# A change to a kernel

A Trainium2 kernel in raw Bass. Each change is traced through the code before it is run; then its result is given, and at the end why.

## The inputs

From the reference program:

~~~python
kernel_name = 'mk_seq_preln_d1_jaxref_r2_f092b4'
_drawn_inputs = setup_inputs
def setup_inputs(seed: int=0):
    np.random.seed(seed)
    _w = jnp.asarray
    def _L0_attn_setup():
        import jax, jax.numpy as jnp
        import numpy as np
        import math
        B, L, D, N = (8, 2048, 512, 16)
        key = jax.random.key(seed)
        k1, k2, k3, k4, k5, k6 = jax.random.split(key, 6)
        return {'x': jax.random.normal(k1, (B, L, D), dtype=jnp.float32), 'delta': jax.random.normal(k2, (D, N, 1), dtype=jnp.float32), 'alpha': jax.random.normal(k3, (D, N, 1), dtype=jnp.float32), 'beta': jax.random.normal(k4, (D, N, 1), dtype=jnp.float32), 'gamma': jax.random.normal(k5, (D, N), dtype=jnp.float32), 'omega': jax.random.normal(k6, (D,), dtype=jnp.float32)}
    _L0_attn_in = _L0_attn_setup()
    def _L0_ffn_setup():
        import jax, jax.numpy as jnp
        import numpy as np
        SL, BS, HS = (1024, 4, 512)
        FF = 2048
        E, RANK, TOPK = (8, 64, 2)
        key = jax.random.key(seed)
        ks = jax.random.split(key, 7)
        s = 0.02
        return {'x': jax.random.normal(ks[0], (SL, BS, HS), jnp.float32), 'expert_weights': jax.random.uniform(ks[1], (SL * BS, TOPK), jnp.float32), 'expert_indices': jax.random.randint(ks[2], (SL * BS, TOPK), 0, E).astype(jnp.int32), 'w1_A': jax.random.normal(ks[3], (E * RANK, HS), jnp.float32) * s, 'w1_B': jax.random.normal(ks[4], (E * RANK, FF), jnp.float32) * s, 'w2_A': jax.random.normal(ks[5], (E * RANK, FF), jnp.float32) * s, 'w2_B': jax.random.normal(ks[6], (E * RANK, HS), jnp.float32) * s}
    _L0_ffn_in = _L0_ffn_setup()
    _d = {'L0_attn_x': _L0_attn_in['x'], 'L0_attn_delta': _L0_attn_in['delta'], 'L0_attn_alpha': _L0_attn_in['alpha'], 'L0_attn_beta': _L0_attn_in['beta'], 'L0_attn_gamma': _L0_attn_in['gamma'], 'L0_attn_omega': _L0_attn_in['omega'], 'L0_ffn_expert_weights': _L0_ffn_in['expert_weights'], 'L0_ffn_expert_indices': _L0_ffn_in['expert_indices'], 'L0_ffn_w1_A': _L0_ffn_in['w1_A'], 'L0_ffn_w1_B': _L0_ffn_in['w1_B'], 'L0_ffn_w2_A': _L0_ffn_in['w2_A'], 'L0_ffn_w2_B': _L0_ffn_in['w2_B']}
    _x0 = _d['L0_attn_x']
    _d['L0_attn_x'] = jax.random.normal(jax.random.fold_in(jax.random.key(seed), 1), (8, 4096, 512), dtype=_x0.dtype)
    del _x0
    return _d
def setup_inputs(seed=0):
    import zlib
    import numpy as np
    out = dict(_drawn_inputs(seed))
    spreads = {}
    factors = {'L0_ffn_expert_weights': 8.0,
     'L0_ffn_w1_A': 8.0,
     'L0_ffn_w1_B': 8.0,
     'L0_ffn_w2_A': 8.0,
     'L0_ffn_w2_B': 8.0}
    for name, (base, spread) in spreads.items():
        noise = np.random.default_rng([zlib.crc32(name.encode()), seed]).standard_normal(out[name].shape)
        drawn = base * np.exp(spread * noise) if base else spread * noise
        out[name] = jnp.asarray(drawn.astype(out[name].dtype))
    for name, factor in factors.items():
        out[name] = (out[name] * factor).astype(out[name].dtype)
    return out
~~~

## The kernel

This version passes the check below. Parts that the changes do not touch are left out, as marked.

~~~python
from contextlib import ExitStack
import concourse.bass as bass
from concourse import mybir
F32 = mybir.dt.float32
I32 = mybir.dt.int32
ALU = mybir.AluOpType
ACT = mybir.ActivationFunctionType
AX_X = mybir.AxisListType.X
P = 128
FAR = 1e36
TINY = 1e-30
EPS = 1e-5
def wait(eng, sem, value):
    if isinstance(value, int) and value <= 0:
        return
    eng.wait_ge(sem, value)
# ... lines 17 to 20 left out
def hold(eng, sem, value, met):
    now(eng, value)
    eng.wait_ge(met, 1)
    wait(eng, sem, value)
def build(nc, x, delta, alpha, beta, gamma, omega, ew, ei, w1a, w1b, w2a, w2b, out, ei_experts=8):
    B, L, D = x.shape
    N = gamma.shape[1]
    CH = L // P
    HB = P // CH
    NH = B // HB
    DG = D // P
    R = B * CH
    UC = P // N
    NU = D // UC
    UT = P // UC
    KD = 2 * UC
    NK = D // KD
    SB = KD // 2
    BT = UT // 2
    NT = NH * DG
    NB = NT * BT
    QB = UC // 2
    CR = 2 * P
    LR = 4
    LBUF = 4
    TB = 4
    NL = P // LR
    LR2 = 4
    PIECES = 16
    PR = P // PIECES
    YP = CH // PR
    ZR = P // 4
    assert UC == 8 and NH == 2 and HB * NH == B and NL % LBUF == 0
    E = ei_experts
    RANK = w1a.shape[0] // E
    T = ei.shape[0]
    TK = ei.shape[1]
    FF = w1b.shape[1]
    ER = E * RANK
    KC = D // P
    FC = FF // P
    TT = T // P
    SQ = 4
    NSEND = TK * TT
    QT = 2 * P
    NQ = (T * TK + E * (QT - 1)) // QT
    NSC = NQ * QT // P
    SL = NQ * QT
# ... lines 69 to 75 left out
    o_rows = out.rearrange("b (c s) d -> s (b c) d", s=P)
    o_tok = out.rearrange("b l d -> (b l) d")
    ctx = ExitStack()
    with ctx:
        def sb(name, shape, dt=F32):
            return ctx.enter_context(nc.sbuf_tensor(name, shape, dt))
        def sem(name):
            return ctx.enter_context(nc.semaphore(name))
        taps_d = nc.dram_tensor("taps_d", [NK, SB, P + ZR, 2], F32).ap()
        decay_d = nc.dram_tensor("decay_d", [NK, P, N, KD], F32).ap()
        y_d = nc.dram_tensor("y_d", [T + 1, D], F32).ap()
# ... lines 87 to 92 left out
        cen = sb("cen", [P, 2, UC, P])
# ... lines 94 to 105 left out
        ident = sb("ident", [P, P])
        own = sb("own", [P, UC])
# ... lines 108 to 112 left out
        cen_row = cen[:].rearrange("p k d r -> p (k d r)")
        xn_row = xn[:].rearrange("p k d r -> p (k d r)")
        par = cen_row[0:NU, 0:8 * P].rearrange("p (a b) -> p a b", a=8)
        zero = xn_row[:, D + 2 * NQ * E:D + 2 * NQ * E + 4 * ZR].rearrange("p (a z) -> p a z", a=2)
        o = D + 2 * NQ * E + 4 * ZR
        slot_init = xn_row[0:NSC, o:o + 2 * P].rearrange("c (p w) -> c p w", w=2)
        assert o + 2 * P <= 2 * UC * P
# ... lines 120 to 134 stand in the diff
        o += LR2 * D
# ... lines 136 to 142 stand in the diff
        tok_x = wide[:].rearrange("p (k h d) -> p k h d", k=2, h=2)
        turned_taps = wide[0:SB // 2, :].rearrange("p (h k i d) -> p h k i d", h=TB, k=2, d=2)
        taps_in = wide[:].rearrange("p (s m) -> p s m", s=SB)
        w1bs = wb_row[:, KC * ER:].rearrange("p (k f) -> p k f", k=2)
        act_h = cen_row.rearrange("p (k f t) -> p k f t", k=2, t=QT)
        tok_t = xn_row[:, 0:KC * QT].rearrange("p (c t) -> p c t", c=KC)
        w2as = xn_row[:, KC * QT:KC * QT + FC * RANK].rearrange("p (f r) -> p f r", f=FC)
        w1as = dk[:, 0, :].rearrange("p (c r) -> p c r", c=KC)
        route_a = carry[:].rearrange("p k c -> p (k c)")[:, 4 * D:4 * D + QT]
        route_o = carry[:].rearrange("p k c -> p (k c)")[:, 0:4 * D].rearrange("p (k h d) -> p k h d", k=2, h=2)
        route_y = chunk_s[:, 0, :]
        assert 4 * D + QT <= 2 * (UC + 1) * P
        carry_row = carry[:].rearrange("p k c -> p (k c)")
        hot = carry_row[:, 0:3 * E * TT].rearrange("p (k e j) -> p k e j", k=3, e=E)
        o = 3 * E * TT
        rank_in = carry_row[:, o:o + E * TT].rearrange("p (e j) -> p e j", e=E)
        o += E * TT
        tmp_e = carry_row[:, o:o + E * TT].rearrange("p (e j) -> p e j", e=E)
        o += E * TT
        e_of = carry_row[:, o:o + E * TT].rearrange("p (e j) -> p e j", e=E)
        o += E * TT
# ... lines 164 to 189 left out
        pick_s = sb("pick_s", [P, 4], I32)
# ... lines 191 to 194 left out
        ps = ctx.enter_context(nc.psum_tensor("ps", [P, 8, 512], F32))
# ... lines 196 to 211 left out
        s_load2 = [sem(f"s_load2{k}") for k in range(LR2)]
        s_free2 = sem("s_free2")
# ... lines 214 to 220 left out
        s_xn = sem("s_xn")
# ... lines 222 to 225 left out
        s_ca = sem("s_ca")
        s_st = sem("s_st")
        s_pe = sem("s_pe")
# ... lines 229 to 235 stand in the diff
        s_rt = sem("s_rt")
        s_rp = sem("s_rp")
        s_slot0 = sem("s_slot0")
# ... lines 239 to 241 left out
        s_wl = sem("s_wl")
        s_wt = sem("s_wt")
        s_wc = sem("s_wc")
# ... lines 245 to 267 left out
        s_pk = sem("s_pk")
        s_s = [sem(f"s_s{k}") for k in range(4)]
        NCONST = 30
# ... lines 271 to 281 stand in the diff
            return xb_row[:, bass.ds(row, P), bass.ds(col, UC)]
        def over_tiles(eng, tile, after_rows=None):
            tile(0, 0, True, False)
            tile(1, 1, False, True)
            tile(2, 0, False, True)
            with eng.Fori(2, TT // 2 + 1) as p:
# ... lines 288 to 290 left out
                after_rows()
            with eng.Fori(TT // 2 + 1, (NQ - 1) // 2) as p:
                tile(p * 2 - 1, 1, False, False)
# ... lines 294 to 301 stand in the diff
            at = q if isinstance(q, int) else eng.snap(q)
            return eng.value_load(t_e[0:1, bass.ds(at, 1)], min_val=0, max_val=E - 1)
        def over_blocks(eng, g, step):
            step(g * NK, True, False)
            with eng.Fori(g * NK + 1, (g + 1) * NK - 1) as i:
# ... lines 307 to 313 stand in the diff
            def const(ins):
                nonlocal n
                n += 1
                ins.then_inc(s_const, 1)
                pool.wait_ge(s_const, n)
            const(pool.memset(om[:], 0.0))
            const(pool.memset(ident[:], 1.0))
            const(pool.affine_select(out=ident[:], in_=ident[:], compare_op=ALU.is_equal, fill=0.0,
                                     base=0, pattern=[[-1, P]], channel_multiplier=1))
            const(pool.memset(own[:], 1.0))
            const(pool.affine_select(out=own[:], in_=own[:], compare_op=ALU.is_ge, fill=0.0,
                                     base=0, pattern=[[-N, UC]], channel_multiplier=1))
            const(pool.affine_select(out=own[:], in_=own[:], compare_op=ALU.is_ge, fill=0.0,
                                     base=N - 1, pattern=[[N, UC]], channel_multiplier=-1))
# ... lines 328 to 333 left out
            const(pool.tensor_tensor(half[:], own[:, 0:2], own[:, 2:4], ALU.add))
            const(pool.tensor_tensor(half[:], half[:], own[:, 4:6], ALU.add))
# ... lines 336 to 362 left out
            def keep(n):
                pool.wait_ge(s_load[n % LBUF], 16 * (n // LBUF + 1))
                pool.tensor_copy(xb_row[:, n * LR:(n + 1) * LR, :], loadbuf[:, n % LBUF, :, 0:P]).then_inc(s_keep, 1)
            def send(c):
# ... lines 367 to 370 left out
                pool.indirect_dma_start(
                    out=slot_d, out_offset=bass.IndirectOffsetOnAxis(ap=pos_col[:, c:c + 1], axis=0),
                    in_=row_col[:, 2 * c:2 * c + 2], in_offset=None,
                    bounds_check=SL - 1, oob_is_err=False).then_inc(s_scat[c % SQ], 16)
# ... lines 375 to 383 left out
            assert NSEND - NK <= sent <= NSEND
            def place_decays(i):
                h = i % 2
                if not isinstance(i, int):
                    h = pool.snap(h)
                dst = near[:, bass.ds(h, 1)].rearrange("p h s z n -> p (h s) z n")[:, :, 0:3:2, :]
                src = dk[:, bass.ds(h, 1)].rearrange("p h (n s d) -> p (h s) d n", s=SB, d=2)
                wait(pool, s_loc, 2 * (i - 1))
                wait(pool, s_dk, 16 * (i + 1))
                pool.tensor_copy(dst, src).then_inc(s_wd, 1)
            def scatter(q, k):
                at = q * 2 if isinstance(q, int) else pool.snap(q * 2)
                for h in range(2):
                    wait(pool, s_s[2 * (1 - k) + h], 16 * ((q + 1) // 2))
                pool.tensor_copy(pick_s[:, 2 * k:2 * k + 2], slot_s[:, bass.ds(at, 2)]).then_inc(s_pk, 1)
                hold(pool, s_pk, q + 1, s_const)
# ... lines 400 to 408 stand in the diff
                        u = 2 * i + k
# ... lines 410 to 416 stand in the diff
                            scatter(NQ - 1, 0)
                        if k == 0:
                            place_decays(i)
# ... lines 420 to 424 left out
                if g == 0:
                    for i in range(NK):
                        centre(i, i == 0, i == NK - 1)
# ... lines 428 to 432 left out
            def gather(q, k):
                at = q * 2 if isinstance(q, int) else pool.snap(q * 2)
# ... lines 435 to 437 left out
                pool.tensor_copy(pick_g[:, 2 * k:2 * k + 2], slot_g[:, bass.ds(at, 2)]).then_inc(s_pg, 1)
                hold(pool, s_pg, q + 1, s_const)
                for h in range(2):
                    pool.indirect_dma_start(
                        out=tok_x[:, k, h, :], out_offset=None, in_=y_d,
                        in_offset=bass.IndirectOffsetOnAxis(ap=pick_g[:, 2 * k + h:2 * k + h + 1], axis=0),
                        bounds_check=T, oob_is_err=False).then_inc(s_g[2 * k + h], 16)
            def stage_up(q, e):
                col = pool.snap(e * RANK)
                wait(pool, s_a, q)
                pool.tensor_copy(w1as, w1at[:, :, bass.ds(col, RANK)]).then_inc(s_w1, 1)
            def stage_down(q, e, b):
                col = pool.snap(e * RANK)
                wait(pool, s_dn, 4 * (q - 1) + b + 1)
                dst = w2as.rearrange("p (h f) r -> p h f r", h=2)[:, :, 2 * b:2 * b + 2, :]
                src = w2at[:, :, bass.ds(col, RANK)].rearrange("p (h f) r -> p h f r", h=2)[:, :, 2 * b:2 * b + 2, :]
                pool.tensor_copy(dst, src).then_inc(s_w2, 1)
            def tile(q, k, first, rows):
                if is_in(q, NQ - 2):
                    gather(q + 2, k)
                if is_in(q, NQ - 1):
                    e = expert(pool, q + 1)
                    stage_up(q + 1, e)
                    stage_down(q + 1, e, 0)
                else:
                    pool.wait_ge(s_w1, NQ)
                    clear(0)
# ... lines 465 to 472 stand in the diff
                        stage_down(q + 1, e, b)
            pool.wait_ge(s_sf, 4)
            pool.wait_ge(s_first, 16 * YP * DG)
            pool.wait_ge(s_yz, 16)
# ... lines 477 to 487 stand in the diff
            pool.wait_ge(s_dn, 4 * NQ)
            pool.wait_ge(s_dv, 2 * DV_STATS)
            centres(1)
# ... lines 491 to 497 stand in the diff
                    r0, row, d0 = piece(g, t, j, per)
                    if stored is not None:
                        y_done, o_done = stored(j)
                        wait(sp, s_first, y_done)
                        wait(sp, s_out, o_done)
                    sp.dma_start(xb_row[:, bass.ds(r0, per), :], x_rows[:, bass.ds(row, per), bass.ds(d0, P)])\
                      .then_inc(s_x, 16)
            y_rows = y_d[0:T].rearrange("(c s) d -> s c d", s=P)
            def stored(g, t):
                def until(j):
                    if g == 1:
                        return 0, 16 * (PIECES - YP) * (DG - 1) + 16 * PIECES * (t - DG) + 16 * (j + 1)
                    if j < YP:
                        return 16 * YP * t + 16 * (j + 1), 0
                    return 0, 16 * (PIECES - YP) * t + 16 * (j + 1 - YP)
                return until
            def store_tile(g, t, pieces):
                for j in pieces:
                    r0, row, d0 = piece(g, t, j)
                    if g == 0 and j < YP:
                        sp.dma_start(y_rows[:, j * PR:(j + 1) * PR, bass.ds(d0, P)],
                                     xb_row[:, bass.ds(r0, PR), :]).then_inc(s_first, 16)
                    else:
                        sp.dma_start(o_rows[:, bass.ds(row, PR), bass.ds(d0, P)],
                                     xb_row[:, bass.ds(r0, PR), :]).then_inc(s_out, 16)
            for j, a in enumerate((delta, alpha, beta)):
                sp.dma_start(par[:, j, :], a.rearrange("(u d) n o -> u (d n o)", d=UC)).then_inc(s_par, 16)
            sp.dma_start(par[:, 3, :], gamma.rearrange("(u d) n -> u (d n)", d=UC)).then_inc(s_par, 16)
# ... lines 526 to 533 left out
            sp.dma_start(y_d[T:T + 1].rearrange("a (p z) -> (a p) z", z=4 * ZR),
                         zero[0:D // (4 * ZR)].rearrange("p a z -> p (a z)")).then_inc(s_yz, 16)
            sp.dma_start(taps_d.rearrange("k s i d -> (k s) i d")[:, P:P + ZR, :]
                         .rearrange("(a p) i d -> p a (i d)", p=P), zero).then_inc(s_tab, 16)
            with sp.Fori(1, NL // LBUF) as q:
                for k in range(LBUF):
                    at = sp.snap(q * (LBUF * LR) + k * LR)
# ... lines 541 to 544 left out
                    sp.dma_start(loadbuf[:, k], x_rows[:, bass.ds(at, LR), :])\
# ... lines 546 to 548 left out
            for k in range(TB):
                sp.wait_ge(s_tapd[k], 16 * (NK // TB))
            sp.wait_ge(s_dec, 16 * NK)
            def load_weights(i, h):
                kb = i % NK if isinstance(i, int) else sp.snap(i % NK)
                row = taps_d[bass.ds(kb, 1)].rearrange("k s i d -> k (s i d)")
                dec = decay_d[bass.ds(kb, 1)].rearrange("k s n d -> (k s) (n d)")
                turned, placed = 2 * (i - 1), i - 1
                kept = 16 * i
                now(sp, turned, placed, kept)
                wait(sp, s_rev, turned)
                src = bass.AP(row.tensor, row.offset, [[2, ZR], [2 * (P + ZR), SB], [1, 2 * P]])
                sp.dma_start(taps_in[h * ZR:(h + 1) * ZR], src).then_inc(s_w[h], 16)
# ... lines 562 to 569 stand in the diff
                        load_weights(t * BT + b + 1, (b + 1) % 2)
                    if b == 1 and not first:
                        wait(sp, s_ev, UT * t)
                    for j in range(2 * PIECES * (b - 1) // (BT - 1), 2 * PIECES * b // (BT - 1)):
                        if first and 0 <= j < PIECES:
                            load_tile(g, t + 1, [j])
                        elif not first and 0 <= j < PIECES:
# ... lines 577 to 588 stand in the diff
                    load_weights(0, 0)
                tile(g, t0, True, False)
                with sp.Fori(t0 + 1, t0 + DG - 1) as t:
# ... lines 592 to 597 stand in the diff
            sp.wait_ge(s_ev, UT * DG)
            store_tile(0, DG - 1, range(YP))
            def up_load(q, k):
                row = sp.snap(expert(sp, q) * RANK)
                wait(sp, s_up, 4 * (q - 1))
# ... lines 603 to 632 stand in the diff
            sp.wait_ge(s_a, NQ)
            load_weights(NK, 0)
            load_weights(NK + 1, 1)
            sp.wait_ge(s_dv, 2 * DV_STATS)
            sp.wait_ge(s_wo, 2 * NQ)
            tiles(1)
            sp.wait_ge(s_ev, UT * NT)
            store_tile(1, NT - 1, range(PIECES))
            for k in range(2):
# ... lines 642 to 648 stand in the diff
            act.wait_ge(s_par, 64)
            act.activation(par[:, 4, :], par[:, 0, :], ACT.Sigmoid).then_inc(s_prep, 1)
            act.activation(par[:, 5, :], par[:, 1, :], ACT.Sigmoid).then_inc(s_prep, 1)
            act.wait_ge(s_prep, 4)
# ... lines 653 to 660 left out
            def table_copied(i):
# ... lines 662 to 664 left out
                act.activation(turned_taps[:, i % TB].rearrange("p k i d -> p k d i"),
                               ps[0:SB // 2, 4 * h, :].rearrange("p (k d i) -> p k d i", k=2, d=2), ACT.Copy)
                act.activation(decays[:, i].rearrange("p n d -> p d n"),
                               ps[:, 4 * h + 1, 0:2 * P].rearrange("p (d n) -> p d n", n=N), ACT.Copy).then_inc(s_cp, 1)
# ... lines 669 to 689 left out
            def steps(i, h, first, final):
                for k in range(2):
# ... lines 692 to 700 left out
                    act.activation(shift_s[:, k, :, 1:CH],
                                   ps[:, QB * k, 2 * P:3 * P]
                                   .rearrange("p (b c) -> p b c", b=HB)[:, :, 0:CH - 1],
                                   ACT.Copy, scale=coef[:, bass.ds(col, 1)]).then_inc(s_sh, 1)
# ... lines 705 to 712 left out
            def reverse(i, k, h):
                dst = wb[:, h, k * QB:(k + 1) * QB]
                src = taps_in[h * ZR:(h + 1) * ZR, k * QB:(k + 1) * QB].rearrange("p s (m d) -> p s d m", d=2)[:, :, :, ::-1]
                wait(act, s_w[h], 16 * (i // 2 + 1))
                wait(act, s_loc, 2 * (i - 1))
                act.activation(dst[0:ZR], src, ACT.Copy)
                act.activation(dst[ZR:2 * ZR, :, :, ZR:P], src[:, :, :, 0:P - ZR], ACT.Copy).then_inc(s_rev, 1)
            def lower(i, k, h):
                taps = wb[:, h, k * QB:(k + 1) * QB]
                wait(act, s_rev, 2 * i + k + 1)
                act.activation(taps[2 * ZR:P, :, :, 2 * ZR:P], taps[0:2 * ZR, :, :, 0:2 * ZR], ACT.Copy)\
                   .then_inc(s_low, 1)
            def reversed_first(g):
                if g == 1:
                    act.wait_ge(s_wz, 2)
                for k in range(2):
                    reverse(g * NK, k, 0)
                lower(g * NK, 0, 0)
            def over_parities(g):
                steps(g * NK, 0, True, False)
                with act.Fori(g * NK // 2, (g + 1) * NK // 2 - 1) as p:
                    steps(p * 2 + 1, 1, False, False)
                    steps(p * 2 + 2, 0, False, False)
                steps((g + 1) * NK - 1, 1, False, True)
# ... lines 737 to 748 stand in the diff
                    act.activation(tok_t[:, 2 * h:2 * h + 2, :].rearrange("p c t -> p (c t)"), ps[:, 6 + h, :],
                                   ACT.Copy)\
                       .then_inc(s_xt, 1)
            def deviation(q, k):
                wait(act, s_tv, 2 * q + 2)
                act.activation(tstd[:, k, :], tmean[:, k, :, 1], ACT.Sqrt, bias=eps[:, 0:1]).then_inc(s_ts, 1)
            def gelu_table():
                act.activation(spare[:], eps[:], ACT.Gelu)
            def load2(n, i):
# ... lines 758 to 764 stand in the diff
                for b in range(4):
                    wait(act, s_up, 4 * q + b + 1)
                    wait(act, s_dn, 4 * q + b - 1)
                    act.activation(act_h[:, b % 2].rearrange("p f t -> p (f t)"),
# ... lines 769 to 776 stand in the diff
                        turned(q + 1)
# ... lines 778 to 787 stand in the diff
            over_tiles(act, tile, lambda: deviations(1))
            reversed_first(1)
            for k in range(2):
                for h in range(2):
                    act.wait_ge(s_s[2 * k + h], 16 * ((NQ + 1 - k) // 2))
            over_parities(1)
        @block.vector
        def _(dve):
            stats1 = wb_row[:, KC * ER:KC * ER + 6 * P].rearrange("p (r f) -> p r f", f=6)
            def row_stats(q):
                for k in range(LBUF):
                    wait(dve, s_load[k], 16 * (q + 1))
                    for r in range(LR):
                        at = q * (LBUF * LR) + k * LR + r
                        if not isinstance(q, int):
                            at = dve.snap(at)
                        ins = dve.bn_stats(stats1[:, bass.ds(at, 1), :].rearrange("p a b -> p (a b)"),
                                           loadbuf[:, k, r, :])
                    ins.then_inc(s_free, 1)
            def row_stats_rest():
                with dve.Fori(1, NL // LBUF) as q:
                    row_stats(q)
                dve.wait_ge(s_free, NL)
# ... lines 811 to 818 stand in the diff
                    nonlocal n
                    n += 1
                    ins.then_inc(s_dv, 1)
# ... lines 822 to 824 left out
                chain(dve.tensor_tensor(m, st[:, 1, :], st[:, 4, :], ALU.add))
# ... lines 826 to 828 left out
                chain(dve.tensor_scalar(r, r, D / 4.0, None, ALU.mult))
                chain(dve.tensor_tensor(r, r, st[:, 2, :], ALU.add))
                chain(dve.tensor_tensor(r, r, st[:, 5, :], ALU.add))
                chain(dve.tensor_scalar(v, r, 1.0 / D, None, ALU.mult))
                dve.wait_ge(s_std, g + 1)
                chain(dve.reciprocal(r, r))
                assert n == (g + 1) * DV_STATS
# ... lines 836 to 838 left out
            dve.tensor_scalar(par[:, 6, :], par[:, 6, :], -1.0, 1.0, ALU.mult, ALU.add).then_inc(s_prep, 1)
# ... lines 840 to 847 left out
            dve.tensor_copy(rate[:], ps[:, 2, 0:NU]).then_inc(s_prep, 1)
            dve.tensor_copy(coef[:], ps[:, 2, NU:2 * NU]).then_inc(s_prep, 1)
            dve.wait_ge(s_const, NCONST)
            dve.wait_ge(s_prep, 11)
            dve.tensor_tensor(own_coef, own[:][:, None, :].to_broadcast([P, NU, UC]),
                              coef[:][:, :, None].to_broadcast([P, NU, UC]), ALU.mult).then_inc(s_own, 1)
            def routing():
                n = 0
                def rt(ins):
                    nonlocal n
                    n += 1
                    ins.then_inc(s_rt, 1)
# ... lines 860 to 896 left out
                rt(dve.tensor_tensor(rowf[:, 0, :, 1], rowf[:, 0, :, 1], small_w[:], ALU.add))
                rt(dve.tensor_scalar(flag[:], flag[:], float(NOWHERE), None, ALU.mult))
                rt(dve.tensor_tensor(posf[:, 1, :], posf[:, 1, :], flag[:], ALU.add))
                rt(dve.tensor_copy(posi[:], posf[:]))
                rt(dve.tensor_tensor(t_le, small[0:1, 3, :][:, None, :].to_broadcast([1, NQ, E]), t_of,
                                     ALU.is_le))
                rt(dve.tensor_reduce(t_ef[:], t_le, AX_X, ALU.add))
                rt(dve.tensor_scalar(t_ef[:], t_ef[:], float(E - 1), None, ALU.min))
                rt(dve.tensor_copy(t_e[:], t_ef[:]))
                assert n == NROUTE, n
# ... lines 907 to 912 left out
            def stage(g, i, k):
                u = 2 * i + k
                wait(dve, s_loc, u - 1)
                wait(dve, s_cen, u + 1)
# ... lines 917 to 925 stand in the diff
                                  .rearrange("p b (d r) -> p r b d", d=2), ALU.add).then_inc(s_ev, 1)
            def steps(g, i, first, final):
                for k in range(2):
                    u = 2 * i + k
                    if not (final and k == 1):
                        stage(g, i if k == 0 else i + 1, 1 - k)
                    wait(dve, s_sh, u + 1)
                    wait(dve, s_ca, u + 1)
                    wait(dve, s_pe, QB * (u - 1))
                    dve.tensor_tensor_scan(state[:, k, :], carry[:, k, CR:CR + P],
# ... lines 936 to 944 stand in the diff
            dve.wait_ge(s_sf, 1)
            dve.tensor_copy(slot_s[:], ps[:, 4, 0:NSC]).then_inc(s_sf, 1)
            dve.tensor_scalar(slot_g[:], ps[:, 4, 0:NSC], float(T), None, ALU.min).then_inc(s_sf, 1)
            dve.tensor_copy(slot_w[:], ps[:, 4, NSC:2 * NSC]).then_inc(s_sf, 1)
            dve.wait_ge(s_sf, 4)
            def token_stats(q, k):
                for h in range(2):
                    wait(dve, s_g[2 * k + h], 16 * (q // 2 + 1))
                    dve.bn_stats(tstat[:, k, h, :], tok_x[:, k, h, :]).then_inc(s_ch, 1)
# ... lines 954 to 964 left out
            def rank_in_half(q):
                wait(dve, s_a, q + 1)
                for h in range(2):
                    for m in range(2):
                        dve.tensor_copy(route_a[m * RANK:(m + 1) * RANK, h * P:(h + 1) * P],
                                        ps[h * RANK:(h + 1) * RANK, 5, 0:P]).then_inc(s_at, 1)
            def rank_out(q):
                wait(dve, s_dn, 4 * (q + 1))
                dve.tensor_copy(route_y, ps[:, 4, 0:P]).then_inc(s_yt, 1)
            def weigh(q, k, h):
                col = 2 * q + h
                col = col if isinstance(col, int) else dve.snap(col)
                wait(dve, s_s[2 * k + h], 16 * (q // 2))
                wait(dve, s_wo, 2 * (q + 1))
                dve.tensor_scalar(route_o[:, k, h, :], ps[:, 6 + h, :], slot_w[:, bass.ds(col, 1)], None, ALU.mult)\
                   .then_inc(s_ys, 1)
            def stage_out(q):
                col = dve.snap(expert(dve, q) * D)
                wait(dve, s_wo, 2 * q)
                dve.tensor_copy(w2bs, w2bd[:, bass.ds(col, D)]).then_inc(s_w3, 1)
            def tile(q, k, first, rows):
                if not first:
                    rank_out(q - 1)
                if is_in(q, NQ - 1):
# ... lines 989 to 994 left out
                if is_in(q, NQ - 2):
                    token_stats(q + 2, k)
                if first:
                    dve.wait_ge(s_w2b, 32)
                    stage_out(0)
# ... lines 1000 to 1017 stand in the diff
            stage(1, NK, 0)
            for h in range(2):
                weigh(NQ - 1, 0, h)
            over_blocks(dve, 1, lambda i, first, final: steps(1, i, first, final))
        @block.tensor
        def _(pe):
            pe.wait_ge(s_prep, 9)
            pe.wait_ge(s_const, NCONST)
            pe.transpose(ps[:, 2, 0:NU], par[:, 7, :], ident[0:NU, 0:NU])
            pe.transpose(ps[:, 2, NU:2 * NU], par[:, 4, :], ident[0:NU, 0:NU]).then_inc(s_tr, 1)
            pe.wait_ge(s_rt, 13)
            pe.matmul(ps[:, 3, 0:E], tri, small[:, 0, :], start=True, stop=True)
            pe.matmul(ps[:, 3, E:2 * E], ones, small[:, 0, :], start=True, stop=True).then_inc(s_rp, 1)
            pe.wait_ge(s_om, 16)
            def table(i):
                h = i % 2
                wait(pe, s_cp, i - 1)
                o = ps[0:SB // 2, 4 * h, :].rearrange("p (k d i) -> p k d i", k=2, d=2)
# ... lines 1036 to 1043 left out
                for k in range(2):
                    ins = pe.transpose(ps[:, 4 * h + 1, k * P:(k + 1) * P], decay[:, 2 * h + k, :], ident[:])
                ins.then_inc(s_tap, 1)
# ... lines 1047 to 1049 left out
            pe.wait_ge(s_cp, NK)
            def chunk(i, k, h):
                u = 2 * i + k
                wait(pe, s_xn, u + 1)
                if k == 0:
                    wait(pe, s_wd, i + 1)
                wait(pe, s_ev, u - 1)
                for d in range(2):
                    for b in range(QB):
                        ins = pe.matmul(ps[b * 2 * N:(b + 1) * 2 * N, QB * k, 2 * P:3 * P],
# ... lines 1060 to 1062 left out
                ins.then_inc(s_cs, 1)
            def local(i, k, h):
                wait(pe, s_low, 2 * i + k + 1)
                for b in (1, 2, 3, 0):
                    if b == 0:
                        wait(pe, s_sh, 2 * i + k + 1)
                    for d in range(2):
                        ins = pe.matmul(ps[:, QB * k + b, d * P:(d + 1) * P], wb[:, h, k * QB + b, d, :],
                                        xn[:, k, 2 * b + d, :], start=(b > 0 and d == 0), stop=False,
                                        skip_group_check=True)
                ins.then_inc(s_loc, 1)
            def between(i, k):
                u = 2 * i + k
                wait(pe, s_st, u + 1)
                for d in range(2):
                    for b in range(QB):
                        rows = slice(b * 2 * N, (b + 1) * 2 * N)
                        ins = pe.matmul(ps[:, QB * k + b, d * P:(d + 1) * P], carry[rows, k, d * P:(d + 1) * P],
                                        state[rows, k, :], start=False, stop=True, skip_group_check=True)
                        if d == 1:
                            ins.then_inc(s_pe, 1)
            def steps(i, h, first):
                for k in range(2):
                    if isinstance(i, int) and i == NK and k == 1:
                        pe.wait_ge(s_ys, 2 * NQ)
# ... lines 1088 to 1091 left out
            def over_halves(g):
                steps(g * NK, 0, True)
                with pe.Fori(g * NK // 2, (g + 1) * NK // 2 - 1) as p:
                    steps(p * 2 + 1, 1, False)
                    steps(p * 2 + 2, 0, False)
# ... lines 1097 to 1118 stand in the diff
                wait(pe, s_ys, 2 * (q - 1))
                for c in range(KC):
                    for h in range(2):
                        o = (c % 2) * QT + h * P
                        ins = pe.transpose(ps[:, 6 + c // 2, o:o + P], tok_x[:, k, h, c * P:(c + 1) * P], ident[:])
                    if c % 2 == 1:
                        ins.then_inc(s_tt, 1)
            def rank(q):
                wait(pe, s_w1, q + 1)
                wait(pe, s_at, 4 * q)
                for c in range(KC):
                    if c % 2 == 0:
                        wait(pe, s_xt, 2 * q + c // 2 + 1)
                    for h in range(2):
                        ins = pe.matmul(ps[h * RANK:(h + 1) * RANK, 5, 0:P], w1as[:, c, :],
                                        tok_t[:, c, h * P:(h + 1) * P],
                                        start=(c == 0), stop=(c == KC - 1), skip_group_check=True)
                ins.then_inc(s_a, 1)
            def up(q, k, b):
# ... lines 1138 to 1141 left out
                for f in range(2):
                    for h in range(2):
                        half_rows = slice(h * RANK, (h + 1) * RANK)
                        c = 2 * b + f
                        ins = pe.matmul(ps[:, 2 * (b % 2) + h, f * QT:(f + 1) * QT],
                                        w1bs[half_rows, k, c * P:(c + 1) * P], route_a[half_rows, :],
                                        start=True, stop=True)
                ins.then_inc(s_up, 1)
            def down(q, b):
# ... lines 1151 to 1154 left out
                for f in range(4):
                    for h in range(2):
                        ins = pe.matmul(ps[h * RANK:(h + 1) * RANK, 4, 0:P],
# ... lines 1158 to 1160 left out
                ins.then_inc(s_dn, 1)
            def widen(q):
                wait(pe, s_yt, q + 1)
                wait(pe, s_w3, q + 1)
                for h in range(2):
                    rows = slice(h * RANK, (h + 1) * RANK)
# ... lines 1167 to 1208 left out
~~~

## The check

Each version is built for the chip and then run in the instruction-level simulator with its race detector on. The run must end, and the outputs must be finite and agree with the reference within bounds. A version can fail by a data race, a semaphore race, a deadlock, NaN or inf, wrong values, a read of memory that it has not written, or a refusal by the build. The simulator fills memory that was never written with NaN and refuses most reads of bytes that still belong to an earlier tile.

## Change 1, to the kernel above

~~~diff
--- before.py
+++ after.py
@@ -120,15 +120,11 @@
         loadbuf = xb[:, 1].rearrange("p a b -> p (a b)")[:, D * N:].rearrange("p (k r d) -> p k r d", k=LBUF, r=LR)
         decays = xb[:, 1].rearrange("p a b -> p (a b)")[:, 0:D * N].rearrange("p (k n d) -> p k n d", k=NK, n=N)
         xb_all = xb[:].rearrange("p h a b -> p (h a b)")
-        load1a = xb_all[:, 0:KC * D].rearrange("p (m d) -> p m d", m=KC)
-        o = KC * D
+        load1a = cen_row.rearrange("p (m d) -> p m d", m=KC)
+        w2at = xb_all[:, 0:FC * ER].rearrange("p (f r) -> p f r", f=FC)
+        o = FC * ER
         load2a = xb_all[:, o:o + KC * FF].rearrange("p (m f) -> p m f", m=KC)
-        o += KC * FF
-        assert o <= P * P
-        o = P * P
-        w2at = xb_all[:, o:o + FC * ER].rearrange("p (f r) -> p f r", f=FC)
-        o += FC * ER
-        w2at_end = o - P * P
+        assert o + KC * FF <= P * P and KC * D == 2 * UC * P
         w2bd = xb_all[:, o:o + E * D]
         o += E * D
         ring2 = xb_all[:, o:o + LR2 * D].rearrange("p (k d) -> p k d", k=LR2)
@@ -136,7 +132,7 @@
         stats2 = xb_all[:, o:o + 6 * P].rearrange("p (r f) -> p r f", f=6)
         o += 6 * P
         w2bs = xb_all[:, o:o + D]
-        assert o + D <= 2 * P * P
+        assert o + D <= P * P
         wb_row = wb[:].rearrange("p h s m d -> p (h s m d)")
         w1at = wb_row[:, 0:KC * ER].rearrange("p (c r) -> p c r", c=KC)
         assert KC * ER == SB * 2 * P and FF == SB * 2 * P
@@ -229,7 +225,6 @@
         s_ev = sem("s_ev")
         s_out = sem("s_out")
         s_first = sem("s_first")
-        s_outa = sem("s_outa")
         s_outb = sem("s_outb")
         s_copy = sem("s_copy")
         s_idx = sem("s_idx")
@@ -271,11 +266,11 @@
         NROUTE = 47
         DV_STATS = 9
         block = ctx.enter_context(nc.Block())
-        def tile_half(i):
-            return (i // BT) % 2
+        def tile_half(g, i):
+            return (i // BT + g) % 2
         xb_row = xb[:].rearrange("p h a b -> p (h a) b")
-        def unit_view(eng, i, k):
-            row = tile_half(i) * P
+        def unit_view(eng, g, i, k):
+            row = tile_half(g, i) * P
             col = (i % BT) * KD + k * UC
             if not isinstance(i, int):
                 row, col = eng.snap(row), eng.snap(col)
@@ -294,8 +289,8 @@
                 tile(p * 2, 0, False, False)
             tile(NQ - 2, 1, False, False)
             tile(NQ - 1, 0, False, False)
-        def turn_bank(c):
-            return c % 4
+        def turn_bank(n):
+            return n % 4
         def is_in(q, n):
             return not isinstance(q, int) or q < n
         def expert(eng, q):
@@ -307,7 +302,7 @@
                 step(i, False, False)
             step((g + 1) * NK - 1, False, True)
         def tiles_in(i, g):
-            return (i // BT) * 16 * PIECES + g * 16 * (TT - PIECES)
+            return (i // BT - g) * 16 * PIECES
         @block.gpsimd
         def _(pool):
             n = 0
@@ -400,9 +395,9 @@
                 for h in range(2):
                     hold(pool, s_ys, 2 * q + h + 1, s_const)
                     pool.indirect_dma_start(
-                        out=o_tok, out_offset=bass.IndirectOffsetOnAxis(ap=pick_s[:, 2 * k + h:2 * k + h + 1], axis=0),
+                        out=o_tok[0:T], out_offset=bass.IndirectOffsetOnAxis(ap=pick_s[:, 2 * k + h:2 * k + h + 1], axis=0),
                         in_=route_o[:, k, h, :], in_offset=None,
-                        bounds_check=B * L - 1, oob_is_err=True, compute_op=ALU.add).then_inc(s_s[2 * k + h], 16)
+                        bounds_check=T - 1, oob_is_err=False, compute_op=ALU.add).then_inc(s_s[2 * k + h], 16)
             def centres(g):
                 def centre(i, first, final):
                     for k in range(2):
@@ -410,7 +405,7 @@
                         if not (g == 0 and isinstance(i, int) and i < BT):
                             wait(pool, s_x, tiles_in(i, g))
                         wait(pool, s_xn, u - 1)
-                        pool.tensor_tensor(cen[:, k].rearrange("p d r -> p r d"), unit_view(pool, i, k),
+                        pool.tensor_tensor(cen[:, k].rearrange("p d r -> p r d"), unit_view(pool, g, i, k),
                                            mean[:, g * P:(g + 1) * P][:, :, None].to_broadcast([P, P, UC]),
                                            ALU.subtract).then_inc(s_cen, 1)
                         if g == 1 and first and k == 0:
@@ -465,8 +460,7 @@
                 if not first:
                     if isinstance(q, int) and q == 1:
                         pool.wait_ge(s_copy, 64)
-                        pool.wait_ge(s_outa, 16 * (PIECES // 2 - YP))
-                        pool.wait_ge(s_outb, 16 * (PIECES // 2))
+                        pool.wait_ge(s_outb, 16 * YP)
                     scatter(q - 1, 1 - k)
                 if is_in(q, NQ - 1):
                     for b in range(1, 4):
@@ -477,11 +471,11 @@
             gather(0, 0)
             gather(1, 1)
             e = expert(pool, 0)
-            pool.wait_ge(s_wc, KC)
-            stage_up(0, e)
-            pool.wait_ge(s_wc, KC + FC)
+            pool.wait_ge(s_wc, FC)
             for b in range(4):
                 stage_down(0, e, b)
+            pool.wait_ge(s_wc, FC + KC)
+            stage_up(0, e)
             over_tiles(pool, tile)
             pool.wait_ge(s_up, 4 * NQ)
             clear(1)
@@ -491,7 +485,7 @@
         @block.sync
         def _(sp):
             def piece(g, t, j, per=PR):
-                v = (t % 2) * P + j * per, g * P + j * per, (t % DG) * P
+                v = ((t + g) % 2) * P + j * per, g * P + j * per, (t % DG) * P
                 return [a if isinstance(a, int) else sp.snap(a) for a in v]
             def load_tile(g, t, pieces, stored=None, per=PR):
                 for j in pieces:
@@ -562,8 +556,6 @@
                 wait(sp, s_wd, placed)
                 wait(sp, s_dk, kept)
                 sp.dma_start(dk[:, h, :], dec).then_inc(s_dk, 16)
-            weights = [(load1a, w1a.rearrange("(m p) d -> p m d", p=P))]
-            weights += [(load2a[:, m, :], w2a[m * P:(m + 1) * P, :]) for m in range(KC)]
             def tile(g, t, first, final):
                 for b in range(BT):
                     if not (first and g == 1 and b == 0) and not (final and b == BT - 1):
@@ -577,12 +569,14 @@
                             store_tile(g, t - 1, [j])
                         elif PIECES <= j < 2 * PIECES and not first and not final:
                             load_tile(g, t + 1, [j - PIECES], stored(g, t - 1))
-                    if final and g == 0 and 4 <= b < 4 + len(weights):
-                        if b == 4:
+                    if final and g == 0 and b >= BT // 2:
+                        if b == BT // 2:
                             sp.wait_ge(s_out, 16 * (PIECES - YP) * t)
                             sp.wait_ge(s_first, 16 * YP * t)
-                        for dst, src in weights[2 * (b - 4):2 * (b - 3)]:
-                            sp.dma_start(dst, src).then_inc(s_wl, 16)
+                        j = b - BT // 2
+                        rows = slice(j * (T // 4), (j + 1) * (T // 4))
+                        sp.dma_start(load2a[:, j, :], w2a[j * P:(j + 1) * P, :]).then_inc(s_wl, 16)
+                        sp.dma_start(o_tok[rows, 0:t * P], y_d[rows, 0:t * P]).then_inc(s_copy, 16)
             def tiles(g):
                 t0 = g * DG
                 if g == 0:
@@ -592,6 +586,8 @@
                     tile(g, t, False, False)
                 tile(g, t0 + DG - 1, False, True)
             tiles(0)
+            sp.wait_ge(s_xn, 2 * NK)
+            sp.dma_start(load1a, w1a.rearrange("(m p) d -> p m d", p=P)).then_inc(s_wl, 16)
             for k in range(SQ):
                 sp.wait_ge(s_scat[k], 16 * (NSEND // SQ))
             sp.dma_start(slots_l[:], slot_d.rearrange("(c p) w -> c p w", p=P)).then_inc(s_slots, 16)
@@ -603,30 +599,22 @@
                 for h in range(2):
                     sp.dma_start(w1bs[h * RANK:(h + 1) * RANK, k, :],
                                  w1b[bass.ds(row, RANK), h * (FF // 2):(h + 1) * (FF // 2)]).then_inc(s_wu[k], 16)
-            r0, d0 = ((DG - 1) % 2) * P, (DG - 1) * P
-            for j in range(YP, PIECES):
-                sp.dma_start(o_rows[:, j * PR:(j + 1) * PR, d0:d0 + P], xb_row[:, r0 + j * PR:r0 + (j + 1) * PR, :])\
-                  .then_inc(s_outa if j < PIECES // 2 else s_outb, 16)
-                if j == PIECES // 2 - 1:
-                    up_load(0, 0)
-                    up_load(1, 1)
-            assert w2at_end <= PIECES // 2 * PR * P
-            sp.wait_ge(s_outb, 16 * (PIECES // 2))
+            def store_last(j):
+                r0, row, d0 = piece(0, DG - 1, j)
+                sp.dma_start(o_rows[:, row:row + PR, d0:d0 + P], xb_row[:, r0:r0 + PR, :]).then_inc(s_outb, 16)
+            up_load(0, 0)
+            for j in range(YP):
+                store_last(j)
+            up_load(1, 1)
+            sp.wait_ge(s_wt, FC + KC)
             w2b_rows = w2b.rearrange("(e r) d -> r e d", r=RANK)
             for h in range(2):
                 sp.dma_start(w2bd[h * RANK:(h + 1) * RANK].rearrange("p (e d) -> p e d", e=E), w2b_rows)\
                   .then_inc(s_w2b, 16)
-            sp.wait_ge(s_first, 16 * YP * DG)
-            for j in range(4):
-                rows = slice(j * (T // 4), (j + 1) * (T // 4))
-                sp.dma_start(o_tok[rows, :], y_d[rows, :]).then_inc(s_copy, 16)
-            sp.wait_ge(s_wt, KC + FC)
-            load_tile(1, DG, [0, 1], per=P // TT)
-            with sp.Fori(1, TT // 2) as p:
-                for k in range(2):
-                    up_load(p * 2 + k, k)
-                    load_tile(1, DG, [p * 2 + k], per=P // TT)
-            with sp.Fori(TT // 2, (NQ - 1) // 2) as p:
+            for j in range(YP, PIECES):
+                up_load(2 + j - YP, j % 2)
+                store_last(j)
+            with sp.Fori((2 + PIECES - YP) // 2, (NQ - 1) // 2) as p:
                 for k in range(2):
                     up_load(p * 2 + k, k)
             up_load(NQ - 1, 0)
@@ -642,7 +630,7 @@
                 for h in range(2):
                     sp.wait_ge(s_s[2 * k + h], 16 * ((NQ + 1 - k) // 2))
             sp.wait_ge(s_copy, 64)
-            sp.wait_ge(s_outa, 16 * (PIECES // 2 - YP))
+            sp.wait_ge(s_outb, 16 * PIECES)
             sp.wait_ge(s_out, 16 * (PIECES - YP) * (DG - 1) + 16 * PIECES * DG)
         @block.scalar
         def _(act):
@@ -737,12 +725,12 @@
             act.wait_ge(s_rt, NROUTE)
             reversed_first(0)
             over_parities(0)
-            def weights_out(c0, c1):
-                for c in range(c0, c1):
-                    dst = w1at[:, c, :] if c < KC else w2at[:, c - KC, :]
-                    act.wait_ge(s_wt, c + 1)
-                    act.activation(dst, ps[:, turn_bank(c), :], ACT.Copy).then_inc(s_wc, 1)
-            weights_out(0, KC)
+            def weights_out(n0, n1):
+                for n in range(n0, n1):
+                    dst = w2at[:, n, :] if n < FC else w1at[:, n - FC, :]
+                    act.wait_ge(s_wt, n + 1)
+                    act.activation(dst, ps[:, turn_bank(n), :], ACT.Copy).then_inc(s_wc, 1)
+            weights_out(0, FC + KC)
             def turned(q):
                 for h in range(2):
                     wait(act, s_tt, 2 * q + h + 1)
@@ -758,7 +746,8 @@
                 at = P + n
                 if not isinstance(n, int):
                     at = act.snap(at)
-                wait(act, s_free2, n - LR2 + 1)
+                if i % 2 == 0:
+                    wait(act, s_free2, n // 2 - 1)
                 act.dma_start(ring2[:, i], x_rows[:, bass.ds(at, 1), :].rearrange("s r d -> s (r d)"))\
                    .then_inc(s_load2[i], 16)
             def tile(q, k, first, rows):
@@ -769,8 +758,6 @@
                                    ps[:, 2 * (b % 2):2 * (b % 2) + 2, :].rearrange("p a t -> p (a t)"),
                                    ACT.Gelu).then_inc(s_ge, 1)
                     if rows and b in (1, 2):
-                        if isinstance(q, int) and q == 1 and b == 1:
-                            act.wait_ge(s_outb, 16 * (PIECES // 2))
                         for i in range(2 * b - 2, 2 * b):
                             load2((q - 1) * LR2 + i, i)
                     if b == 2 and is_in(q, NQ - 1):
@@ -778,10 +765,7 @@
                 if is_in(q, NQ - 2):
                     deviation(q + 2, k)
                     gelu_table()
-            act.wait_ge(s_outa, 16 * (PIECES // 2 - YP))
-            weights_out(KC, KC + FC // 2)
             deviation(0, 0)
-            weights_out(KC + FC // 2, KC + FC)
             turned(0)
             deviation(1, 1)
             gelu_table()
@@ -811,8 +795,14 @@
             def row_stats2(n, i):
                 at = n if isinstance(n, int) else dve.snap(n)
                 wait(dve, s_load2[i], 16 * (n // LR2 + 1))
-                dve.bn_stats(stats2[:, bass.ds(at, 1), :].rearrange("p a b -> p (a b)"),
-                             ring2[:, i, :]).then_inc(s_free2, 1)
+                dve.bn_stats(stats2[:, bass.ds(at, 1), :].rearrange("p a b -> p (a b)"), ring2[:, i, :])
+            def keep2(q, i):
+                at = P + (q - 1) * LR2 + i
+                if not isinstance(q, int):
+                    at = dve.snap(at)
+                wait(dve, s_outb, 16 * ((q - 1) // 2 + 1))
+                dve.tensor_copy(xb_row[:, bass.ds(at, 2), :],
+                                ring2[:, i:i + 2, 0:P]).then_inc(s_free2, 1)
             def statistics(g, st_of):
                 n = g * DV_STATS
                 def chain(ins):
@@ -917,9 +907,9 @@
                 dve.tensor_tensor(xn[:, k], cen[:, k],
                                   rstd[:, g * P:(g + 1) * P][:, None, :].to_broadcast([P, UC, P]),
                                   ALU.mult).then_inc(s_xn, 1)
-            def add(i, k):
+            def add(g, i, k):
                 u = 2 * i + k
-                view = unit_view(dve, i, k)
+                view = unit_view(dve, g, i, k)
                 wait(dve, s_pe, QB * (u + 1))
                 view = view.rearrange("p r (b d) -> p r b d", d=2)
                 dve.tensor_tensor(view, view, ps[:, QB * k:QB * k + QB, 0:2 * P]
@@ -936,9 +926,9 @@
                                            shift_s[:, k].rearrange("p b c -> p (b c)"), 0.0,
                                            ALU.mult, ALU.add).then_inc(s_st, 1)
                     if not (first and k == 0):
-                        add(i if k == 1 else i - 1, 1 - k)
+                        add(g, i if k == 1 else i - 1, 1 - k)
                 if final:
-                    add(i, 1)
+                    add(g, i, 1)
             dve.wait_ge(s_keep, NL)
             stage(0, 0, 0)
             over_blocks(dve, 0, lambda i, first, final: steps(0, i, first, final))
@@ -1000,18 +990,20 @@
                 if rows:
                     for i in range(LR2 // 2):
                         row_stats2((q - 1) * LR2 + i, i)
+                    keep2(q, 0)
                 if is_in(q, NQ - 1):
                     rank_in_half(q + 1)
                 if rows:
                     for i in range(LR2 // 2, LR2):
                         row_stats2((q - 1) * LR2 + i, i)
+                    keep2(q, LR2 // 2)
             token_stats(0, 0)
             for h in range(2):
                 normal(0, 0, h)
             token_stats(1, 1)
             rank_in_half(0)
             def spread():
-                dve.wait_ge(s_free2, P)
+                dve.wait_ge(s_free2, P // 2)
                 statistics(1, stats2)
             over_tiles(dve, tile, spread)
             rank_out(NQ - 1)
@@ -1097,22 +1089,24 @@
                 steps((g + 1) * NK - 1, 1, False)
             over_halves(0)
             between(NK - 1, 1)
+            def turn_weights(n0, n1):
+                for n in range(n0, n1):
+                    wait(pe, s_wc, n - 3)
+                    for m in range(KC):
+                        src = load2a[:, m, n * P:(n + 1) * P] if n < FC \
+                            else load1a[:, m, (n - FC) * P:(n - FC + 1) * P]
+                        ins = pe.transpose(ps[:, turn_bank(n), m * P:(m + 1) * P], src, ident[:])
+                    ins.then_inc(s_wt, 1)
+            pe.wait_ge(s_ev, UT * DG - 1)
+            pe.wait_ge(s_wl, 16 * KC)
+            turn_weights(0, FC)
             pe.wait_ge(s_ev, UT * DG)
-            pe.wait_ge(s_wl, 16 * (1 + KC))
-            def turn_weights(c0, c1):
-                for c in range(c0, c1):
-                    wait(pe, s_wc, c - 3)
-                    for m in range(KC):
-                        src = load1a[:, m, c * P:(c + 1) * P] if c < KC \
-                            else load2a[:, m, (c - KC) * P:(c - KC + 1) * P]
-                        ins = pe.transpose(ps[:, turn_bank(c), m * P:(m + 1) * P], src, ident[:])
-                    ins.then_inc(s_wt, 1)
-            turn_weights(0, KC)
             pe.wait_ge(s_slots, 16)
             pe.transpose(ps[:, 4, 0:NSC], slots_l[:, :, 0], ident[0:NSC, 0:NSC])
             pe.transpose(ps[:, 4, NSC:2 * NSC], slots_l[:, :, 1], ident[0:NSC, 0:NSC]).then_inc(s_sf, 1)
-            turn_weights(KC, KC + FC)
-            pe.wait_ge(s_wc, KC + FC)
+            pe.wait_ge(s_wl, 16 * (KC + 1))
+            turn_weights(FC, FC + KC)
+            pe.wait_ge(s_wc, FC + KC)
             pe.wait_ge(s_sf, 4)
             def turn(q, k):
                 wait(pe, s_tn, 2 * q + 2)
~~~

### Trace

1. Inventory.
- Layout: `load1a` moves to `cen`; `w2at`, `w2bd`, `ring2`, `stats2`, `w2bs` move to half 0 of `xb`, where `load2a` shifts to 8192.
- `s_outa` goes; `tile_half`, `unit_view`, `piece`, `add` take `g`, flipping halves for g=1; `tiles_in` changes.
- Scatter: `o_tok[0:T]`, bound `T - 1`, drops allowed; its waits change. `stage_up` moves behind `stage_down`.
- sp: `w2a` loads and y copies go in the last tile, `load1a` after `s_xn`; `store_last` is spread between `up_load` calls; `load_tile(1, DG, ...)` goes.
- act: one `weights_out`; `load2` waits change. DVE: `keep2` is new, and `s_free2` counts pairs. PE: turn order and waits change.

2. Numbers: B=8, L=4096, D=512, N=16, so CH=32, DG=4, UC=8, UT=16, NK=32, BT=8, PIECES=16, PR=8, YP=4, KC=4, FC=16, E=8, RANK=64, T=4096, NQ=39. Space: `w2at` takes 0 to 8192, `load2a` 8192 to 16384, equal to P*P. `w2bd` takes 8192 to 12288, `ring2` to 14336, `stats2` to 15104, `w2bs` to 15616. All asserts hold, and `KC * D` is 2048 = 2\*8\*128.

3. Is half 0 free when `load2a` arrives? Tile 3 sits in half (3+0)%2 = 1, tile 2 in half 0. In the final tile the store range gives pieces 0-3 at b=1, 4-8 at b=2, 9-12 at b=3 and 13-15 at b=4, all after `wait(sp, s_ev, UT * t)` = 48. The new block follows at b=4 with `s_out` >= 16\*12\*3 and `s_first` >= 16\*4\*3, exactly the totals for tiles 0 to 2. Loads j=0..3 go out at b=4..7. Half 0 is idle, and `w2at` writes follow through `s_wl` and `s_wt`.

4. Is `out` of batch 0 complete before the scatter? Columns 0:384 come from `y_d` by four copies, 64 on `s_copy`, after tiles 0-2 reached `y_d`. Columns 384:512 come from `store_last(0..3)`; those 32 chunk rows are batch 0. Pool waits `s_copy` 64 and `s_outb` 64 before its first scatter, at q=1. `store_tile(0, DG - 1, range(YP))` writes other `y_d` columns than the copies read, and gathers wait for `s_first` 256.

5. Does the scatter lose real tokens? Real indices lie below 4096. Padding must be at least T, since `slot_g` needs `min` with `T`; under the new bound it is dropped. Pieces 4 to 15 write batches 1 and up, outside `o_tok[0:T]`, so the removed wait for them is not needed.

6. `load1a` over `cen`. The last reader in the first phase is `stage`, which increments `s_xn`; u runs 0..63, so `sp.wait_ge(s_xn, 2 * NK)` = 64 covers it. The next writer, `act_h`, needs `s_up`, which needs `w1as`, which needs `s_wc` = FC+KC, after the transposes. Ordered.

7. PE enters `turn_weights(0, FC)` at `s_ev` 63. Add u=62 (k=0, banks 0-3) is the 63rd increment; u=63 reads banks 4-7. `turn_bank` is n%4, banks 0-3. The skill page on PSUM puts collisions at bank × quadrant, and these banks differ. n=4 waits `s_wc` 1, so bank 0 was copied out. Bank 4 is written only after `s_ev` 64. `w1at` at n=16..19 lies in `wb` half 0, whose matmuls precede on PE.

8. Aliases of `load2a`: sp waits `s_wt` 20 before the `w2bd` loads; act has passed `weights_out` (all `s_wt`) before any `load2`; `stats2` follows `s_load2`; `w2bs` follows `s_w2b`. Each new owner is behind the transposes.

9. `keep2`: q=1 writes rows 128..131 of `xb_row`, q=2 rows 132..135, both piece 0, waiting `s_outb` 16; q=9 needs piece 4 and waits 80; q=31 and 32 need piece 15 and wait 256. The other readers of rows for pieces 0-3, the `y_d` stores, are covered by `s_first` 256 at Pool, then `s_g` at DVE. Shapes are [128, 2, 128] on both sides, in SBUF on DVE. Data: row P+n of x, columns 0:128, which is what `piece(1, 4, j)` would fetch into half (4+1)%2 = 1.

10. Ring reuse: n=4 waits `s_free2` 1, the keep of rows 0 and 1; n=5 rides on it; n=6 waits 2. Thirty-two row tiles give 64 increments, the `P // 2` of `spread`. The bn_stats of both rows precede the keep on a strict FIFO engine, and the keep itself carries the increment.

11. Deadlock? `store_last(j)` follows `up_load(j - 2)`, waiting `s_up` 4*(j-3): j=4 needs 4, j=15 needs 48, tile 11. DVE needs piece 15 only at tile 31. Loads run q=0, 1, 2..13, then Fori from 7 gives 14..37, then 38; parity matches `s_wu`. sp's wait for `s_wt` 20 needs `s_slots` and `load1a`, both issued earlier by sp. Act's `weights_out` needs only PE. No cycle.

12. Second phase: `tiles_in(32, 1)` = 3\*256, the tiles 1-3 loaded; at i=40 it is 1024, tile 5. Tile 4 reaches Pool through `s_dv` 18, after all keeps. Tile 5 loads into half 0 after `s_wo` 78, `s_a` 39 and `s_dv`, when weights, ring and statistics are finished. Tile 6 returns to half 1 behind `stored(1, 4)`. `s_out` totals are unchanged, and `s_outb` 256 is waited at the end.

13. Partial counts. PE waits `s_wl` 64 while the fifth DMA, `load1a`, may be in flight; Pool waits `s_outb` 64 and DVE 16, 32 and so on with later pieces in flight. The Trainium skill warns that two DMAs in flight on one semaphore can meet a wait early on silicon. Can the check see that? All increments of each semaphore come from sp's single queue. The printed `stored(j)` already waits 16*(j+1) on `s_first` and `s_out` with all sixteen stores issued, then overwrites those bytes, in a version that passes. That is evidence of acceptance, though the waiter there is sp itself, so the risk stays open.

14. Weighing. Layout, halves, counts and loops agree. The riskiest new access is `keep2` overwriting tile 3 in half 1, closed by `wait(dve, s_outb, 16 * ((q - 1) // 2 + 1))` if same-queue increments count as ordered. Should it fail, a semaphore race on `s_wl` or `s_outb` is the likeliest cause. The forecast is a pass.

Verdict before the run: it passes the check (chance of passing: 75 in 100).

### Result

The version failed with a semaphore race.

~~~text
SemaphoreRace: PE (I-6830) waits for semaphore $158 s_wl >= 64, which can be met by SP (I-2464) (incremented it to 48), SP (I-2466) (incremented it to 64) and also by SP (I-2466) (incremented it to 64), SP (I-2469) (incremented it to 80): on hardware the wait may pass after either.
~~~

## Why change 1 failed

Another version passed the same check. Against the failing version (the hunks that bear on the fault; 3 others are left out):

~~~diff
--- before.py
+++ after.py
@@ -225,6 +225,7 @@
         s_ev = sem("s_ev")
         s_out = sem("s_out")
         s_first = sem("s_first")
+        s_wl1 = sem("s_wl1")
         s_outb = sem("s_outb")
         s_copy = sem("s_copy")
         s_idx = sem("s_idx")
@@ -587,7 +588,7 @@
                 tile(g, t0 + DG - 1, False, True)
             tiles(0)
             sp.wait_ge(s_xn, 2 * NK)
-            sp.dma_start(load1a, w1a.rearrange("(m p) d -> p m d", p=P)).then_inc(s_wl, 16)
+            sp.dma_start(load1a, w1a.rearrange("(m p) d -> p m d", p=P)).then_inc(s_wl1, 16)
             for k in range(SQ):
                 sp.wait_ge(s_scat[k], 16 * (NSEND // SQ))
             sp.dma_start(slots_l[:], slot_d.rearrange("(c p) w -> c p w", p=P)).then_inc(s_slots, 16)
@@ -613,6 +614,7 @@
                   .then_inc(s_w2b, 16)
             for j in range(YP, PIECES):
                 up_load(2 + j - YP, j % 2)
+                sp.wait_ge(s_outb, 16 * j)
                 store_last(j)
             with sp.Fori((2 + PIECES - YP) // 2, (NQ - 1) // 2) as p:
                 for k in range(2):
@@ -800,7 +802,10 @@
                 at = P + (q - 1) * LR2 + i
                 if not isinstance(q, int):
                     at = dve.snap(at)
-                wait(dve, s_outb, 16 * ((q - 1) // 2 + 1))
+                if isinstance(q, int):
+                    dve.wait_ge(s_outb, 16 * YP)
+                else:
+                    dve.wait_ge(s_outb, 16 * ((q - 1) // 2 + 1))
                 dve.tensor_copy(xb_row[:, bass.ds(at, 2), :],
                                 ring2[:, i:i + 2, 0:P]).then_inc(s_free2, 1)
             def statistics(g, st_of):
@@ -1104,7 +1109,7 @@
             pe.wait_ge(s_slots, 16)
             pe.transpose(ps[:, 4, 0:NSC], slots_l[:, :, 0], ident[0:NSC, 0:NSC])
             pe.transpose(ps[:, 4, NSC:2 * NSC], slots_l[:, :, 1], ident[0:NSC, 0:NSC]).then_inc(s_sf, 1)
-            pe.wait_ge(s_wl, 16 * (KC + 1))
+            pe.wait_ge(s_wl1, 16)
             turn_weights(FC, FC + KC)
             pe.wait_ge(s_wc, FC + KC)
             pe.wait_ge(s_sf, 4)
~~~

The four `load2a` DMAs raise `s_wl` to 64 and `load1a` raises it to 80, on one semaphore. PE waits with `pe.wait_ge(s_wl, 16 * KC)`, 64. SP issues `load1a` after `sp.wait_ge(s_xn, 2 * NK)`; nothing on SP before it waits for `s_wl` or for work that PE does after its wait. So I-2469, which brings the count to 80 and by that total is `load1a`, may be in flight while I-2466 (to 64) is unfinished. Its partial increments can fill the 64, and PE may start `turn_weights(0, FC)` on an unlanded `load2a` row block.

The rule is in the message and in the skill page on DMA: when two DMAs in flight share a semaphore, early engine completions of the later one can satisfy a wait meant for the earlier. The page reports stale data from this on trn2, so a run on a chip could read stale weights too; that was not tried here. The passing kernel waited `16 * (1 + KC)`, the total of all five.

The repair puts `load1a` on `s_wl1`, with `pe.wait_ge(s_wl1, 16)`. `s_wl` then totals 64, so the wait needs every increment: a cure.

The trace in hindsight. Step 13 found the right wait, "PE waits `s_wl` 64 while the fifth DMA, `load1a`, may be in flight", and cited the rule, then let it go. It leaned on the passing `stored(j)` although, as it noted itself, there SP waits on its own DMAs, while here PE waits on SP's; the passing of that line settles neither the checker's view of another engine nor the chip. The old `16 * (1 + KC)` was a full total, and the change to a partial one was visible.

Step 9 took the `keep2` waits as enough by their counts, 16 on `s_outb` among them, with later stores in flight. Step 4 rested in the same way on Pool's 64 on `s_outb`, with later stores possibly in flight. The message names neither. The passing version changes what both rest on: `keep2` with an integer `q` waits `16 * YP`, and `sp.wait_ge(s_outb, 16 * j)` precedes each later `store_last(j)`. The loop's waits below 64 come later on the same DVE queue, so they are already met.

To carry over. When a change turns a wait for a DMA semaphore's full total into a wait for part of it, check that no later DMA on that semaphore can be issued before the earlier ones have landed; if one can, the count does not identify which data arrived.
